# A change to a kernel

A Trainium2 kernel in raw Bass. Each change is traced through the code before it is run; then its result is given, and at the end why.

## The inputs

From the reference program:

~~~python
kernel_name = 'mk_conv_seq_d2_conv_nchw256_r2_6fe9de'
~~~

The reference program's inputs, by name, type and shape:

~~~text
x: float32 [8, 128, 32, 32]
L0_conv_norm_w: float32 [128]
L0_conv_norm_b: float32 [128]
L0_conv_wq: float32 [128, 128]
L0_conv_bq: float32 [128]
L0_conv_wk: float32 [128, 128]
L0_conv_bk: float32 [128]
L0_conv_wv: float32 [128, 128]
L0_conv_bv: float32 [128]
L0_conv_wp: float32 [128, 128]
L0_conv_bp: float32 [128]
L1_conv_w1: float32 [49, 32]
L1_conv_b1: float32 [32]
L1_conv_w2: float32 [32, 3]
L1_conv_b2: float32 [3]
L1_conv_wr: float32 [128, 128]
~~~

## The kernel

This version passes the check below. Parts that the changes do not touch are left out, as marked.

~~~python
from contextlib import ExitStack
import numpy as np
import concourse.bass as bass
from concourse import mybir
F32 = mybir.dt.float32
F32R = mybir.dt.float32r
ALU = mybir.AluOpType
ACT = mybir.ActivationFunctionType
AX = mybir.AxisListType
B, C, SIDE = 8, 128, 32
N = SIDE * SIDE
P = 128
HALF = 512
TILES = N // P
GROUPS = 16
GN_EPS = 1e-6
SCALE = float(C) ** -0.5
# ... lines 18 to 42 left out
T_END = T_COS + N
# ... lines 44 to 65 left out
def halves(t):
# ... lines 67 to 69 left out
    hi = short(t)
    return hi, short(t - hi)
def thirds(t, hi, lo):
    t[0:NF], t[K_MID:K_MID + NF], t[K_LO:K_LO + NF] = hi, lo, hi
def shape_tables():
# ... lines 75 to 83 left out
    for a in range(-r, r + 1):
# ... lines 85 to 88 left out
        o.append(z.T @ (dft.conj().T @ wrapped @ dft) @ z)
# ... lines 90 to 111 left out
    for c in range(2):
        for hl in range(16):
            for a in range(NZ):
                for q in range(NZ):
                    v = z[16 * c + hl, a]
                    syn[hl * NZ + q, T_PR + c * P + a * NZ + q] = v
                    for half in (0, LO):
                        syn[half + a * NZ + q, T_EX + c * CH + hl * NZ + q] = -v
# ... lines 120 to 132 left out
    for i, (a, b) in enumerate(taps):
# ... lines 134 to 146 left out
def attention_filter_kernel(nc, x, norm_w, norm_b, wq, bq, wk, bk, wv, bv, wp, bp, w1, b1, w2, b2,
                            wr, xt, anh, anl, syh, syl, gam, misc, out):
    x_v = x.rearrange("b c h w -> b c (h w)")
    out_v = out.rearrange("b c h w -> c b (h w)")
    with ExitStack() as ctx:
        def sb(name, shape, dt=F32):
            return ctx.enter_context(nc.sbuf_tensor(name, shape, dt))
        def sem(name):
            return ctx.enter_context(nc.semaphore(name))
        X = sb("X", [P, B * N])
        T = sb("T", [P, N])
        XTF = sb("XTF", [P, N])
        HNH, HNL = sb("HNH", [P, N], F32R), sb("HNL", [P, N], F32R)
        QK = sb("QK", [P, 4 * N], F32R)
        QH, QL, KH, KL = (QK[:, i * N:(i + 1) * N] for i in range(4))
        VH, VL = sb("VH", [P, TILES, P], F32R), sb("VL", [P, TILES, P], F32R)
        E = sb("E", [P, 4 * N])
        ETH = sb("ETH", [P, 2 * TILES * HALF], F32R)
        ETL = sb("ETL", [P, 2 * TILES * HALF], F32R)
        XTH, XTL = sb("XTH", [P, TILES, P], F32R), sb("XTL", [P, TILES, P], F32R)
        R = sb("R", [P, B * UR])
        ANH, ANL = sb("ANH", [P, UW], F32R), sb("ANL", [P, UW], F32R)
        MISC = sb("MISC", [P, M_END])
        WRAW = E[:, 0:5 * P].rearrange("p (i c) -> p i c", i=5)
        WT = E[:, 5 * P:9 * P].rearrange("p (i c) -> p i c", i=4)
        WPT = E[:, 9 * P:10 * P]
        WH, WL = sb("WH", [P, 4, P], F32R), sb("WL", [P, 4, P], F32R)
        VEC = sb("VEC", [P, 6])
# ... lines 175 to 180 stand in the diff
        GA, GB = sb("GA", [P, 1]), sb("GB", [P, 1])
        GAO = sb("GAO", [P, 1])
        MINUS_HALF, ONE = sb("MINUS_HALF", [P, 1]), sb("ONE", [P, 1])
        HALF_POWER = sb("HALF_POWER", [P, 1])
        UNUSED = sb("UNUSED", [P, 1])
        NMX, RS, RI = sb("NMX", [P, 2]), sb("RS", [P, 4]), sb("RI", [P, 4])
        W1, B1, W2 = sb("W1", [NK, HID]), sb("B1", [HID, 1]), sb("W2", [HID, 3])
        B2 = sb("B2", [NK, 3])
        C25, W1S, HIDV = sb("C25", [NF, B]), sb("W1S", [NF, HID]), sb("HIDV", [HID, B])
        ML = sb("ML", [NK, ML_END, B])
# ... lines 191 to 193 left out
        def images(k):
            return slice(BATCHES[k][0], BATCHES[k][0] + BATCHES[k][1])
        K = sb("K", [NK, B])
        K3 = sb("K3", [K_ROWS, 2 * B], F32R)
        PS = ctx.enter_context(nc.psum_tensor("PS", [P, 8 * HALF], F32))
        eye = MISC[:, M_EYE:M_EYE + P]
        avg = MISC[:, M_AVG:M_AVG + P]
        QI, KI, VI, RI_ = 0, 1, 2, 3
        def s_bank(t):
            return PS[:, (t % 2) * N:(t % 2 + 1) * N]
        def bank(i, n=HALF, parts=P):
            return PS[0:parts, i * HALF:i * HALF + n]
        ET_BANK, PV_BANK, MISC_BANK = 4, 6, 7
# ... lines 207 to 212 stand in the diff
        def carve(n):
            a = at[0]
            at[0] += n
            return ETH[:, a:a + n], ETL[:, a:a + n]
        SYH, SYL = carve(T_END)
        SYL = SYL[:, 0:T_COS]
        RTH, RTL = carve(4 * P)
        V3 = carve(P)[0]
        KB = carve(P)[0]
# ... lines 222 to 227 stand in the diff
        R3S = XTF[0:NK, 4 * P:5 * P]
        G3S = XTF[0:NK, 7 * P:8 * P]
        GC = XTF[0:CH, 5 * P:5 * P + B * 4 * NZ]
# ... lines 231 to 237 stand in the diff
            p_s v_mx a_exp v_ri g_scl p_tr a_hi v_lo
            p_pv v_x1 g_x1 p_xt a_xh v_xl p_u a_ur
            g_m2 g_mag p_c25 v_c25 p_hid v_hid p_par v_par v_ml v_n2 g_nr a_lam v_ex a_ex p_sum v_k
            p_k3 a_k3 v_k3 g_g3z p_g v_g
# ... lines 242 to 245 left out
        def passes(hi1, lo1, hi2, lo2):
            return ((hi1, hi2), (hi1, lo2), (lo1, hi2))
# ... lines 248 to 257 left out
        def is_later(n):
            return not isinstance(n, int) or n > 0
        @block.sync
        def _(sp):
# ... lines 262 to 264 left out
            sp.wait_ge(s["d_vec"], 16 * 6)
# ... lines 266 to 271 left out
            for b in range(1, B):
                sp.dma_start(X[:, b * N:(b + 1) * N], x_v[b]).then_inc(s["d_xs"], 16)
# ... lines 274 to 277 left out
            with sp.Fori(0, B - 1) as b:
                sp.wait_ge(s["v_o"], 2 * b + 2)
                sp.dma_start(out_v[:, bass.ds(b, 1), :], X[:, bass.ds(b * N, N)])\
                    .then_inc(s["d_out"], 16)
            for h in range(2):
                half = slice(h * HALF, (h + 1) * HALF)
                sp.wait_ge(s["v_o"], 2 * (B - 1) + h + 1)
                sp.dma_start(out_v[:, B - 1, half], X[:, (B - 1) * N + h * HALF:][:, 0:HALF])\
# ... lines 286 to 288 left out
        def _(pe):
            def mm(o, a, b_, start, stop):
                return pe.matmul(o, a, b_, start=start, stop=stop)
            pe.wait_ge(s["d_misc"], 16)
            def group_norm_mean(n, bk_):
                pe.wait_ge(s["v_st"], 3 * n + 3)
                mm(bank(bk_)[:, GN1_AT:GN1_AT + 1], avg, MV[:, 0:1], True, True)\
                    .then_inc(s["p_gn1"], 1)
            def group_norm_variance(n, bk_):
                pe.wait_ge(s["v_gn"], 6 * n + 2)
                mm(bank(bk_)[:, GN2_AT:GN2_AT + 1], avg, GD[:], True, True).then_inc(s["p_gn2"], 1)
            group_norm_mean(0, PV_BANK)
            pe.wait_ge(s["d_w"], 16 * 3)
            pe.wait_ge(s["d_w2"], 16 * 2)
            for slot, i in enumerate((0, 1, 3, 4)):
                ins = pe.transpose(bank(MISC_BANK)[:, slot * P:(slot + 1) * P], WRAW[:, i, :], eye)
            ins.then_inc(s["p_wt"], 1)
            group_norm_variance(0, PV_BANK)
            pe.wait_ge(s["v_wpt"], 1)
            pe.wait_ge(s["v_gn"], 3)
            pe.wait_ge(s["d_vec"], 16 * 6)
            mm(bank(PV_BANK)[:, 0:P], WRAW[:, 2, :], WPT, True, True)
# ... lines 311 to 323 stand in the diff
                                                      HNH[:, h * HALF:(h + 1) * HALF],
# ... lines 325 to 337 stand in the diff
                                 r[:, h * HALF:(h + 1) * HALF], n == 0, n == 2)
                ins.then_inc(s["p_s"], 1)
            def transposes(b, t):
                pe.wait_ge(s["g_scl"], TILES * b + t + 1)
                for k in range(2):
                    if is_later(b) or t > 0:
                        pe.wait_ge(s["v_lo"], 2 * (TILES * b + t) + k - 1)
                    for j in range(4):
                        c0 = (t % 4) * N + (4 * k + j) * P
                        ins = pe.transpose(bank(ET_BANK + k)[:, j * P:(j + 1) * P],
                                           E[:, c0:c0 + P], eye)
                    ins.then_inc(s["p_tr"], 1)
            def values(b, h, c, pv=PV_BANK):
                if c == 0:
                    pe.wait_ge(s["v_lo"], 16 * b + 8 * h + 8)
                    if pv == PV_BANK and (is_later(b) or h > 0):
# ... lines 354 to 358 left out
                for j in (2 * c, 2 * c + 1):
                    e0 = (h * TILES + j) * HALF
                    for n, (a, r) in enumerate(passes(VH[:, j, :], VL[:, j, :],
                                                      ETH[:, e0:e0 + HALF], ETL[:, e0:e0 + HALF])):
                        ins = mm(bank(pv), a, r, j == 0 and n == 0, j == TILES - 1 and n == 2)
# ... lines 364 to 367 left out
            def out_project(p, h, nxt):
                pe.wait_ge(s["v_ol"], 2 * p + h + 1)
                if h == 0:
                    if is_later(p):
                        pe.wait_ge(s["a_ur"], p)
                else:
                    pe.wait_ge(s["v_xl"], 2 * p + 1)
                    if nxt:
                        pe.wait_ge(s["v_gn"], 6 * p + 15)
                d_ = slice(h * HALF, (h + 1) * HALF)
                for n, (a, r) in enumerate(passes(WH[:, VI, :], WL[:, VI, :],
                                                  HNH[:, d_], HNL[:, d_])):
                    ins = mm(bank(MISC_BANK), a, r, n == 0, n == 2)
                ins.then_inc(s["p_op"], 1)
            def x1_transposes(p, h):
                pe.wait_ge(s["v_x1"], 2 * p + h + 1)
                for j in range(4):
                    c0 = h * HALF + j * P
                    ins = pe.transpose(bank(MISC_BANK)[:, j * P:(j + 1) * P], T[:, c0:c0 + P], eye)
                ins.then_inc(s["p_xt"], 1)
            def features(t, o):
                start, width, at = ana_cols(t)
                cols = slice(start, start + width)
                for n, (a, r) in enumerate(passes(XTH[:, t, :], XTL[:, t, :],
# ... lines 392 to 401 left out
            def rt(n):
                pe.wait_ge(s["g_rst"], 2 * n + 2)
                if is_later(n):
# ... lines 405 to 407 left out
                for i, c in enumerate((1, 2, 3, 0)):
# ... lines 409 to 411 left out
            def r3(n, after_mix=True):
# ... lines 413 to 417 left out
                for c in range(2):
                    w = slice(T_PR + c * P, T_PR + (c + 1) * P)
                    d_ = slice((2 + c) * P, (3 + c) * P)
                    for a, r in passes(SYH[0:CH, w], SYL[0:CH, w], RTH[0:CH, d_], RTL[0:CH, d_]):
                        ins = mm(bank(5)[:, 0:P], a, r, m == 0, m == 5)
                        m += 1
                ins.then_inc(s["p_r3"], 1)
            def v3(n):
                pe.wait_ge(s["a_r3"], n + 1)
                pe.wait_ge(s["a_g3s"], n + 1)
                mm(bank(5)[:, P:2 * P], G3S, R3S, True, True).then_inc(s["p_v3"], 1)
            def vt(n):
                pe.wait_ge(s["v_gl"], n + 1)
                for i in range(4):
                    d_ = slice(i * P, (i + 1) * P)
                    g = slice(i * CH, (i + 1) * CH)
                    jobs = list(passes(GH[0:CH, g], GL[0:CH, g], RTH[0:CH, d_], RTL[0:CH, d_]))
                    if i >= 2:
                        if i == 2:
                            pe.wait_ge(s["v_v3l"], n + 1)
                        w = slice(T_EX + (i - 2) * CH, T_EX + (i - 1) * CH)
                        jobs += [(SYH[:, w], V3), (SYL[0:NK, w], V3[0:NK, :])]
                    for m, (a, r) in enumerate(jobs):
                        ins = mm(bank(6)[0:CH, d_], a, r, m == 0, m == len(jobs) - 1)
                ins.then_inc(s["p_vt"], 1)
            def khat(n, h):
# ... lines 444 to 446 left out
                if is_later(n):
                    pe.wait_ge(s["a_kh2"], 2 * n + h - 1)
                w = slice(T_COS + h * HALF, T_COS + (h + 1) * HALF)
                mm(bank(2 + h), KB[0:K_ROWS, :], SYH[0:K_ROWS, w], True, True)\
                    .then_inc(s["p_kh"], 1)
            def z(b, h):
# ... lines 453 to 456 left out
                d_ = slice((2 + h) * P, (3 + h) * P)
                for a, r in passes(VTH[0:CH, d_], VTL[0:CH, d_], SYH[0:CH, T_U2:T_U2 + HALF],
                                   SYL[0:CH, T_U2:T_U2 + HALF]):
                    jobs.append((bank(h), a, r))
                w = slice(T_U1 + h * 256, T_U1 + (h + 1) * 256)
                grid = bank(h).rearrange("c (h w) -> c h w", w=SIDE)
                for i in range(2):
                    d_ = slice(i * P, (i + 1) * P)
                    for a, r in passes(VTH[0:CH, d_], VTL[0:CH, d_], SYH[0:CH, w], SYL[0:CH, w]):
                        jobs.append((grid[:, :, 16 * i:16 * (i + 1)], a,
                                     r.rearrange("c (h w) -> c h w", w=16)))
                for m, (o, a, r) in enumerate(jobs):
                    ins = mm(o, a, r, m == 0, m == len(jobs) - 1)
                ins.then_inc(s["p_z"], 1)
            def mix(b, h, last=False):
# ... lines 472 to 475 left out
                if is_later(b):
                    pe.wait_ge(s["v_o"], 2 * b + h - 1)
                d_ = slice(h * HALF, (h + 1) * HALF)
                for m, (a, r) in enumerate(passes(WH[:, RI_, :], WL[:, RI_, :],
                                                  ZH[:, d_], ZL[:, d_])):
                    ins = mm(bank(MIX_BANK[h]), a, r, m == 0, m == 2)
                ins.then_inc(s["p_o"], 1)
# ... lines 483 to 491 stand in the diff
                    if cur:
                        if t >= 2:
                            pe.wait_ge(s["a_exp"], TILES * b + t - 1)
                        scores(b, t)
# ... lines 496 to 508 left out
                        if t == 3:
                            values(p, 1, 1)
                            x1_transposes(p, 0)
                        if t == 4:
                            values(p, 1, 2)
# ... lines 514 to 519 stand in the diff
                    if t == 4:
                        if prev:
                            pe.wait_ge(s["v_xl"], 2 * p + 1)
                        if cur:
                            group_norm_bias(b)
                        if nxt:
                            group_norm_mean(b + 1, MISC_BANK)
                        elif cur:
# ... lines 528 to 532 left out
                    if t == 6:
# ... lines 534 to 537 left out
                        if cur:
                            if not prev:
                                pe.wait_ge(s["v_w1s"], 1)
                            values(b, 0, 0)
                    if t == 7:
                        if prev:
                            x1_transposes(p, 1)
                        if cur:
# ... lines 546 to 551 stand in the diff
                    project(b + 1, KI, "p_k", N)
                if prev:
                    analysis(p)
            def centre(k):
                pe.wait_ge(s["g_mag"], k + 1)
                o = bank(BATCHES[k][2])
                for i, b in enumerate(range(B)[images(k)]):
                    ins = mm(o[0:NF, i:i + 1], R[:, b * UR + UO + 2 * CH + NF:b * UR + UO + UA],
                             MISC[:, M_MEAN:M_MEAN + 1], True, True)
                ins.then_inc(s["p_c25"], 1)
            def hidden(k):
                _, n, at_, _, _ = BATCHES[k]
                pe.wait_ge(s["v_c25"], k + 1)
                mm(bank(at_)[0:HID, HID_AT:HID_AT + n], W1S[:], C25[:, images(k)], True, True)\
                    .then_inc(s["p_hid"], 1)
            def parameters(k):
                _, n, at_, _, _ = BATCHES[k]
                pe.wait_ge(s["v_hid"], k + 1)
                for j in range(3):
                    ins = mm(bank(at_)[0:NK, PAR_AT + j * n:PAR_AT + (j + 1) * n],
# ... lines 572 to 574 left out
            def kernel_sum(k):
                _, n, _, at_, _ = BATCHES[k]
                pe.wait_ge(s["a_ex"], k + 1)
                mm(bank(at_)[0:NK, SUM_AT:SUM_AT + n], MISC[0:NK, M_ONES:M_ONES + NK],
                   ML[:, ML_K, images(k)], True, True).then_inc(s["p_sum"], 1)
            def kernel_thirds(k):
                _, n, _, at_, _ = BATCHES[k]
                pe.wait_ge(s["v_k"], k + 1)
                for g, w in enumerate((M_SEL, M_SELT)):
                    ins = mm(bank(at_)[0:K_ROWS, K3_AT + g * n:K3_AT + (g + 1) * n],
                             MISC[0:NK, w:w + K_ROWS], K[:, images(k)], True, True)
                ins.then_inc(s["p_k3"], 1)
            def borders(k, part):
# ... lines 588 to 593 left out
                for i in range(BORDER_PARTS[part], BORDER_PARTS[part + 1]):
                    if i < 2 * NZ:
                        ins = mm(bank(at_)[0:CH, g_at + i * 2 * n:g_at + (i + 1) * 2 * n],
                                 GAMR[:, i * CH:(i + 1) * CH], k3, True, True)
                    else:
                        c = i - 2 * NZ
                        ins = mm(bank(at_)[0:NK, G3_AT + c * n:G3_AT + (c + 1) * n],
# ... lines 601 to 638 left out
            def step(i, more):
# ... lines 640 to 643 left out
                if more:
                    r3(i + 1, after_mix=is_later(i))
# ... lines 646 to 675 left out
                    pe.wait_ge(s["v_k3"], 2)
                if i == 3:
                    pe.wait_ge(s["v_g"], 6)
                mix(i, 1, last=more == 0)
# ... lines 680 to 686 stand in the diff
                act.dma_start(VEC[:, i:i + 1], v.rearrange("(c a) -> c a", a=1))\
                    .then_inc(s["d_vec"], 16)
# ... lines 689 to 698 stand in the diff
            def value_hi(b, k, prev):
                act.wait_ge(s["d_xt"], 16 * b + 16)
                if prev and k == 0:
                    act.wait_ge(s["p_vf"], b)
                if prev and k == 1:
                    act.wait_ge(s["p_pv"], 2 * b)
                act.activation(VH[:, 4 * k:4 * k + 4, :], xt_half(k), ACT.Copy)\
                    .then_inc(s["a_vh"], 1)
            def out_hi(p, h, pv=PV_BANK):
                act.wait_ge(s["p_pv"], 2 * p + h + 1)
# ... lines 709 to 723 stand in the diff
                               bias=NMX[:, t % 2:t % 2 + 1],
                               accum_out=RS[:, t % 4:t % 4 + 1]).then_inc(s["a_exp"], 1)
            def et_hi(b, t):
                h, i = t // 4, t % 4
                et = ETH[:, :].rearrange("p (h j n) -> p h j n", h=2, j=TILES)
                for k in range(2):
                    act.wait_ge(s["p_tr"], 2 * (TILES * b + t) + k + 1)
                    act.activation(et[:, h, 4 * k:4 * k + 4, i * P:(i + 1) * P],
                                   bank(ET_BANK + k).rearrange("p (j n) -> p j n", j=4),
                                   ACT.Copy).then_inc(s["a_hi"], 1)
            def misc_hi(dst, done, n, out_sem):
                act.wait_ge(s[done], n)
                act.activation(dst, bank(MISC_BANK).rearrange("p (j n) -> p j n", j=4), ACT.Copy)\
                    .then_inc(s[out_sem], 1)
            def k_hi(n):
# ... lines 739 to 743 left out
                act.activation(KB[0:K_ROWS, :], K3[:, col:col + 1].bitcast(F32)
                               .broadcast_to([K_ROWS, P]), ACT.Copy).then_inc(s["a_kbh"], 1)
            def g_hi(n):
                act.wait_ge(s["v_gf"], n + 1)
                if is_later(n):
                    act.wait_ge(s["p_vt"], n)
                act.activation(GH[0:CH, :], GF[0:CH, :], ACT.Copy).then_inc(s["a_gh"], 1)
            def khat_copy(n, h):
                act.wait_ge(s["p_kh"], 2 * n + h + 1)
                if is_later(n):
                    act.wait_ge(s["g_kx"], 2 * n + h - 1)
                act.activation(KHAT[:, h * HALF:(h + 1) * HALF], bank(2 + h), ACT.Copy)\
                    .then_inc(s["a_kh2"], 1)
            def copy(dst, src, done, n, out_sem):
                act.wait_ge(s[done], n)
                act.activation(dst, src, ACT.Copy).then_inc(s[out_sem], 1)
            def z_hi(b, h):
                d_ = slice(h * HALF, (h + 1) * HALF)
                copy(ZH[:, d_], ZF[:, d_], "v_z", 2 * b + h + 1, "a_zh")
# ... lines 763 to 766 left out
            def g3_copy(n):
# ... lines 768 to 771 left out
                act.activation(G3S.rearrange("p (s c) -> p s c", s=2)[:, :, 0:NK],
                               G3C[:, n * NK:(n + 1) * NK].rearrange("p (s c) -> p s c", s=1)
                               .broadcast_to([NK, 2, NK]), ACT.Copy).then_inc(s["a_g3s"], 1)
            def v3_hi(n):
                copy(V3, bank(5)[:, P:2 * P], "p_v3", n + 1, "a_v3h")
            def vt_hi(n):
                copy(VTH[0:CH, :], bank(6, HALF, CH), "p_vt", n + 1, "a_vth")
# ... lines 779 to 787 stand in the diff
                    if cur and t >= 2:
                        et_hi(b, t - 2)
                    if prev and t == 1:
                        et_hi(p, 7)
# ... lines 792 to 807 left out
                if nxt:
                    project_hi(QH, 0, BQS[:, 0:1], "p_q", "a_qh", b + 1)
                    project_hi(KH, N, VEC[:, 3:4], "p_k", "a_kh", b + 1)
# ... lines 811 to 814 left out
            def features_copy(p, at_):
                act.wait_ge(s["p_u"], p + 1)
                act.activation(R[:, bass.ds(p * UR, UR)], bank(at_, UR), ACT.Copy)\
# ... lines 818 to 822 left out
            def kernel_exp(k):
                act.wait_ge(s["v_ex"], k + 1)
                act.activation(ML[:, ML_K, images(k)], ML[:, ML_E, images(k)], ACT.Exp,
                               scale=-1.0).then_inc(s["a_ex"], 1)
            def thirds_hi(k):
                b0, n, _, at_, _ = BATCHES[k]
                act.wait_ge(s["p_k3"], k + 1)
                act.activation(K3[:, 2 * b0:2 * (b0 + n)],
                               bank(at_)[0:K_ROWS, K3_AT:K3_AT + 2 * n], ACT.Copy)\
# ... lines 832 to 883 left out
        def _(dve):
            TT, TS, STT = dve.tensor_tensor, dve.tensor_scalar, dve.scalar_tensor_tensor
            def stats(n):
                for h in range(2):
                    dve.bn_stats(STAT[:, 6 * h:6 * h + 6], X[:, bass.ds(n * N + h * HALF, HALF)])\
                        .then_inc(s["v_st"], 1)
                dve.wait_ge(s["v_st"], 3 * n + 2)
            def stats_end():
                dve.bn_aggr(MV[:], STAT[:]).then_inc(s["v_st"], 1)
            def group_norm_a(n, bk_):
                dve.wait_ge(s["p_gn1"], n + 1)
                TT(GM[:], bank(bk_)[:, GN1_AT:GN1_AT + 1], MV[:, 0:1], ALU.subtract)\
                    .then_inc(s["v_gn"], 1)
                dve.wait_ge(s["v_gn"], 6 * n + 1)
                TS(GD[:], GM[:], GM[:, 0:1], MV[:, 1:2], ALU.mult, ALU.add)\
                    .then_inc(s["v_gn"], 1)
            def group_norm_b(n, bk_):
                dve.wait_ge(s["p_gn2"], n + 1)
                TS(GS[:], bank(bk_)[:, GN2_AT:GN2_AT + 1], GN_EPS, None, ALU.add)\
                    .then_inc(s["v_gn"], 1)
            def group_norm_c(n):
                if is_later(n):
                    dve.wait_ge(s["v_gao"], n)
                    dve.wait_ge(s["p_bv"], n)
                dve.wait_ge(s["g_gn"], n + 1)
                TS(GA[:], GD[:], VEC[:, 0:1], None, ALU.mult).then_inc(s["v_gn"], 1)
                dve.wait_ge(s["v_gn"], 6 * n + 4)
                TS(GS[:], GM[:], MV[:, 0:1], GA[:, 0:1], ALU.add, ALU.mult)\
                    .then_inc(s["v_gn"], 1)
                dve.wait_ge(s["v_gn"], 6 * n + 5)
                TS(GB[:], GS[:], -1.0, VEC[:, 1:2], ALU.mult, ALU.add).then_inc(s["v_gn"], 1)
                dve.wait_ge(s["v_gn"], 6 * n + 6)
            def bias_of(n):
# ... lines 917 to 955 stand in the diff
                    dve.wait_ge(s[done], 2 * b + h + 1)
# ... lines 957 to 962 stand in the diff
                    .then_inc(s["v_mx"], 1)
            def row_sum(b, t):
                dve.wait_ge(s["a_exp"], TILES * b + t + 1)
                dve.reciprocal(RI[:, t % 4:t % 4 + 1], RS[:, t % 4:t % 4 + 1])\
                    .then_inc(s["v_ri"], 1)
            def et_lo(b, t):
                h, i = t // 4, t % 4
                etl, eth = (e[:, :].rearrange("p (h j n) -> p h j n", h=2, j=TILES)
                            for e in (ETL, ETH))
                for k in range(2):
                    dve.wait_ge(s["a_hi"], 2 * (TILES * b + t) + k + 1)
                    part = (slice(None), h, slice(4 * k, 4 * k + 4), slice(i * P, (i + 1) * P))
                    TT(etl[part], bank(ET_BANK + k).rearrange("p (j n) -> p j n", j=4),
                       eth[part].bitcast(F32), ALU.subtract).then_inc(s["v_lo"], 1)
            def misc_lo(lo, hi, done, n, out_sem):
                dve.wait_ge(s[done], n)
                TT(lo, bank(MISC_BANK).rearrange("p (j n) -> p j n", j=4), hi.bitcast(F32),
                   ALU.subtract).then_inc(s[out_sem], 1)
            def out_lo(p, h, pv=PV_BANK):
                d_ = slice(h * HALF, (h + 1) * HALF)
                dve.wait_ge(s["a_oh"], 2 * p + h + 1)
                STT(out=HNL[:, d_], in0=bank(pv), scalar=GAO[:, 0:1],
                    in1=HNH[:, d_].bitcast(F32), op0=ALU.mult, op1=ALU.subtract)\
                    .then_inc(s["v_ol"], 1)
            def residual(p, h):
# ... lines 988 to 990 left out
                STT(out=T[:, h * HALF:(h + 1) * HALF], in0=bank(MISC_BANK),
                    scalar=BV[:, bass.ds(p, 1)], in1=X[:, bass.ds(p * N + h * HALF, HALF)],
                    op0=ALU.add, op1=ALU.add).then_inc(s["v_x1"], 1)
            def lo(dst, full, hi, done, n, out_sem):
                dve.wait_ge(s[done], n)
                TT(dst, full, hi.bitcast(F32), ALU.subtract).then_inc(s[out_sem], 1)
            def g_full(n):
                if is_later(n):
                    dve.wait_ge(s["v_gl"], n)
                gc = GC[:, bass.ds(n * 4 * NZ, 4 * NZ)]
                TT(GF[0:CH, :].rearrange("p (c w q) -> p c w q", c=4, w=16),
                   gc.rearrange("p (c a q) -> p c a q", c=4, a=1).broadcast_to([CH, 4, 16, NZ]),
                   MISC[0:CH, M_MASK:M_MASK + 16].rearrange("p (c w q) -> p c w q", c=1, q=1)
                   .broadcast_to([CH, 4, 16, NZ]), ALU.mult).then_inc(s["v_gf"], 1)
# ... lines 1005 to 1013 left out
            def z_sum(b, h):
                d_ = slice(h * HALF, (h + 1) * HALF)
                dve.wait_ge(s["p_z"], 2 * b + h + 1)
                dve.wait_ge(s["g_kx"], 2 * b + h + 1)
                if is_later(b):
                    dve.wait_ge(s["g_zl"], 2 * b + h - 1)
                TT(ZF[:, d_], bank(h), KX[:, d_], ALU.add).then_inc(s["v_z"], 1)
            def z_lo_last(h):
                d_ = slice(h * HALF, (h + 1) * HALF)
                lo(ZL[:, d_], ZF[:, d_], ZH[:, d_], "a_zh", 2 * (B - 1) + h + 1, "v_zl")
            def result(b, h):
                dve.wait_ge(s["p_o"], 2 * b + h + 1)
                xs = X[:, bass.ds(b * N + h * HALF, HALF)]
                TT(xs, bank(MIX_BANK[h]), xs, ALU.add).then_inc(s["v_o"], 1)
# ... lines 1028 to 1035 stand in the diff
                    if prev and t == 4:
                        misc_lo(XTL[:, 0:4, :], XTH[:, 0:4, :], "a_xh", 2 * p + 1, "v_xl")
                    if cur and t == 6:
                        if prev:
                            dve.wait_ge(s["v_ol"], 2 * b)
                        dve.tensor_copy(GAO[:], GA[:]).then_inc(s["v_gao"], 1)
# ... lines 1042 to 1045 left out
                    if nxt and t == 6:
                        group_norm_c(b + 1)
# ... lines 1048 to 1053 left out
                    if nxt and t == 2:
                        dve.wait_ge(s["d_xs"], 16 * (B - 1))
                        stats(b + 1)
                    if nxt and t == 5:
                        group_norm_b(b + 1, MISC_BANK)
# ... lines 1059 to 1080 left out
                    if not prev and t == 3:
                        dve.wait_ge(s["p_w1s"], 1)
                        dve.tensor_copy(W1S[:], bank(PV_BANK)[0:NF, W1S_AT:W1S_AT + HID])\
                            .then_inc(s["v_w1s"], 1)
# ... lines 1085 to 1096 left out
                if nxt:
                    project_lo(QL, QH, 0, BQS[:, 0:1], "a_qh", "v_ql", b + 1)
                    project_lo(KL, KH, N, VEC[:, 3:4], "a_kh", "v_kl", b + 1)
# ... lines 1100 to 1109 left out
            def hidden_copy(k):
                _, n, at_, _, _ = BATCHES[k]
                dve.wait_ge(s["p_hid"], k + 1)
                TS(HIDV[:, images(k)], bank(at_)[0:HID, HID_AT:HID_AT + n], B1[:, 0:1], 0.0,
                   ALU.add, ALU.max).then_inc(s["v_hid"], 1)
            of = [0]
            def m(i, n=1):
                return ML[:, i:i + n, images(of[0])]
            def wide(i, n):
                return m(i).broadcast_to([NK, n, BATCHES[of[0]][1]])
            def params(k):
                _, n, at_, _, _ = BATCHES[k]
                of[0] = k
                dve.wait_ge(s["p_par"], k + 1)
                for j, row in enumerate((ML_P, ML_P + 1, ML_P2)):
                    ins = TS(m(row), bank(at_)[0:NK, PAR_AT + j * n:PAR_AT + (j + 1) * n]
                             .rearrange("p (a b) -> p a b", a=1), B2[:, j:j + 1], None, ALU.add)
# ... lines 1127 to 1131 left out
            def mlp_size(k):
                of[0] = k
                small(STT(out=m(ML_ABS, 2), in0=m(ML_P, 2), scalar=-1.0, in1=m(ML_P, 2),
                          op0=ALU.mult, op1=ALU.max))
                settle()
                small(TT(m(ML_BIG), m(ML_ABS), m(ML_ABS + 1), ALU.max))
                settle()
                small(TS(m(ML_TINY), m(ML_BIG), 1e-36, None, ALU.is_lt))
                small(TS(m(ML_RB), m(ML_BIG), 1e-36, None, ALU.max))
# ... lines 1141 to 1143 left out
            def mlp_norm(k):
                of[0] = k
                small(TT(m(ML_S, 4), m(ML_P, 4), wide(ML_RB, 4), ALU.mult))
                settle()
                p1 = ML[:, ML_S + 1:ML_S + 4:2, images(k)]
                small(TT(p1, p1, wide(ML_TINY, 2), ALU.add))
                settle()
                small(TT(m(ML_SQ, 2), m(ML_S, 2), m(ML_S, 2), ALU.mult))
                settle()
                TT(m(ML_N2), m(ML_SQ), m(ML_SQ + 1), ALU.add).then_inc(s["v_n2"], 1)
            def mlp_sign(k):
                of[0] = k
                small(TS(m(ML_GE), m(ML_S + 1), 0.0, None, ALU.is_lt))
                small(TS(m(ML_GE + 1), m(ML_S + 1), 0.0, None, ALU.is_ge))
                small(TS(m(ML_SGN), m(ML_S), 0.0, None, ALU.is_ge))
                settle()
                small(TS(m(ML_SGN), m(ML_SGN), 2.0, -1.0, ALU.mult, ALU.add))
                settle()
            def mlp_angle(k):
                of[0] = k
                dve.wait_ge(s["g_nr"], k + 1)
                small(TT(m(ML_M), m(ML_A + 1), m(ML_NR), ALU.add))
                settle()
                small(TT(m(ML_D), m(ML_M), m(ML_A), ALU.subtract))
                small(TT(m(ML_NN), m(ML_M), m(ML_M), ALU.mult))
                settle()
                small(TT(m(ML_SC, 2), m(ML_GE, 2), wide(ML_D, 2), ALU.mult))
                small(TT(m(ML_NN), m(ML_NN), m(ML_SQ), ALU.add))
# ... lines 1172 to 1177 left out
            def mlp_axes(k):
# ... lines 1179 to 1184 left out
                small(STT(out=m(ML_UV), in0=m(ML_SC + 1), scalar=y_, in1=m(ML_UV), op0=ALU.mult,
                          op1=ALU.subtract))
                small(STT(out=m(ML_UV + 1), in0=m(ML_SC), scalar=y_, in1=m(ML_UV + 1),
                          op0=ALU.mult, op1=ALU.add))
                small(dve.reciprocal(m(ML_L2), m(ML_L2)))
                settle()
            def mlp_exponent(k):
                of[0] = k
                small(STT(out=m(ML_LAM, 2), in0=m(ML_LAM, 2), scalar=2.0, in1=m(ML_LAM, 2),
                          op0=ALU.mult, op1=ALU.mult))
                small(TT(m(ML_UV, 2), m(ML_UV, 2), m(ML_UV, 2), ALU.mult))
                settle()
                small(dve.reciprocal(m(ML_LAM, 2), m(ML_LAM, 2)))
                small(TT(m(ML_UV, 2), m(ML_UV, 2), wide(ML_RN, 2), ALU.mult))
                settle()
                small(TT(m(ML_UV, 2), m(ML_UV, 2), m(ML_LAM, 2), ALU.mult))
                settle()
                TT(m(ML_E), m(ML_UV), m(ML_UV + 1), ALU.add).then_inc(s["v_ex"], 1)
            def kernel_of(k):
                b0, n, _, at_, _ = BATCHES[k]
                of[0] = k
                dve.wait_ge(s["p_sum"], k + 1)
                small(TS(ML[:, ML_RS, images(k)], bank(at_)[0:NK, SUM_AT:SUM_AT + n], KEPS, None,
                         ALU.add))
# ... lines 1209 to 1211 left out
                TT(K[:, images(k)], ML[:, ML_K, images(k)], ML[:, ML_RS, images(k)], ALU.mult)\
# ... lines 1213 to 1302 left out
        def _(pool):
            TT = pool.tensor_tensor
            pool.memset(MINUS_HALF[:], -0.5).then_inc(s["g_one"], 1)
            pool.memset(ONE[:], 1.0).then_inc(s["g_one"], 1)
            pool.memset(HALF_POWER[:], 0.5).then_inc(s["g_half"], 1)
            pool.wait_ge(s["g_half"], 1)
            pool.memset(UNUSED[:], 0.0).then_inc(s["g_zero"], 1)
            pool.memset(GAO[:], 1.0).then_inc(s["g_x1"], 1)
            pool.wait_ge(s["g_one"], 1)
            def rstd(n):
                pool.wait_ge(s["v_gn"], 6 * n + 3)
                TT(GD[:], GS[:], MINUS_HALF[:], ALU.pow).then_inc(s["g_gn"], 1)
            def hn_lo(b):
                pool.wait_ge(s["a_hh"], b + 2)
                for h in range(2):
                    d_ = slice(h * HALF, (h + 1) * HALF)
                    TT(HNL[:, d_], XTF[:, d_], HNH[:, d_].bitcast(F32), ALU.subtract)\
                        .then_inc(s["g_hl"], 1)
            def value_lo(b, k):
# ... lines 1322 to 1328 stand in the diff
                TT(e, e, RI[:, t % 4:t % 4 + 1].broadcast_to([P, N]), ALU.mult)\
                    .then_inc(s["g_scl"], 1)
            def keep_x1(p, h):
                pool.wait_ge(s["v_x1"], 2 * p + h + 1)
                pool.tensor_copy(X[:, bass.ds(p * N + h * HALF, HALF)],
                                 T[:, h * HALF:(h + 1) * HALF]).then_inc(s["g_x1"], 1)
            def rst(n):
                if is_later(n):
# ... lines 1337 to 1344 left out
            def k_x1(n, h):
                d_ = slice(h * HALF, (h + 1) * HALF)
                pool.wait_ge(s["a_kh2"], 2 * n + h + 1)
                if is_later(n):
                    pool.wait_ge(s["v_z"], 2 * n + h - 1)
                TT(KX[:, d_], KHAT[:, d_], X[:, bass.ds(n * N + h * HALF, HALF)], ALU.mult)\
                    .then_inc(s["g_kx"], 1)
            def z_lo(b, h):
                d_ = slice(h * HALF, (h + 1) * HALF)
                pool.wait_ge(s["a_zh"], 2 * b + h + 1)
                TT(ZL[:, d_], ZF[:, d_], ZH[:, d_].bitcast(F32), ALU.subtract)\
                    .then_inc(s["g_zl"], 1)
            def image(b, cur, prev, nxt):
                p = b - 1
                for t in range(TILES):
# ... lines 1360 to 1370 left out
                    if nxt and t == 5:
                        rstd(b + 1)
                    if not nxt and t == 7:
                        root(0)
                    if cur:
                        scale(b, t)
# ... lines 1377 to 1383 left out
            def magnitude(k):
                pool.wait_ge(s["a_ur"], BATCHES[k][0] + BATCHES[k][1])
                f = FR[:, images(k), :]
                TT(f, f, f, ALU.mult).then_inc(s["g_m2"], 1)
                pool.wait_ge(s["g_m2"], 3 * k + 1)
                TT(f[:, :, 0:NF], f[:, :, 0:NF], f[:, :, NF:2 * NF], ALU.add)\
# ... lines 1390 to 1394 left out
                TT(f[:, :, NF:2 * NF], f[:, :, 0:NF],
                   HALF_POWER[:].rearrange("p (a b) -> p a b", a=1)
                   .broadcast_to([P, BATCHES[k][1], NF]), ALU.pow).then_inc(s["g_mag"], 1)
            def root(k):
                pool.wait_ge(s["v_n2"], k + 1)
                TT(ML[:, ML_NR, images(k)], ML[:, ML_N2, images(k)],
# ... lines 1401 to 1432 left out
def kernel(**inputs):
# ... lines 1434 to 1439 left out
    named = [(n, np.ascontiguousarray(inputs[n])) for n in _ORDER] \
        + [("xt", np.ascontiguousarray(tokens.reshape(B, P, N)))] + list(tables.items())
# ... lines 1442 to 1449 left out
~~~

## The check

Each version is built for the chip and then run in the instruction-level simulator with its race detector on. The run must end, and the outputs must be finite and agree with the reference within bounds. A version can fail by a data race, a semaphore race, a deadlock, NaN or inf, wrong values, a read of memory that it has not written, or a refusal by the build. The simulator fills memory that was never written with NaN and refuses most reads of bytes that still belong to an earlier tile.

## Change 1, to the kernel above

~~~diff
--- before.py
+++ after.py
@@ -175,6 +175,7 @@
         WVF = sb("WVF", [P, P])
         BQS, BVP = sb("BQS", [P, 1]), sb("BVP", [P, 1])
         BV = sb("BV", [P, B])
+        BQK0 = sb("BQK0", [P, 2])
         STAT = sb("STAT", [P, 12])
         MV = sb("MV", [P, 2])
         GM, GD, GS = sb("GM", [P, 1]), sb("GD", [P, 1]), sb("GS", [P, 1])
@@ -207,6 +208,7 @@
         PAR_AT, SUM_AT, K3_AT, HID_AT = 32, 64, 96, 120
         G_AT, G3_AT = 128, 192
         GN1_AT, GN2_AT, GN3_AT, W1S_AT = 256, 288, 304, 320
+        BQK_AT = 384
         LAST_PV_BANK, LAST_U_BANK = 0, 1
         MIX_BANK = (5, 7)
         at = [0]
@@ -222,6 +224,7 @@
         GH, GL = carve(4 * CH)
         VTH, VTL = carve(4 * P)
         ZH, ZL = carve(N)
+        W0H, W0L = (e[:, 0:2 * P].rearrange("p (i c) -> p i c", i=2) for e in (ETH, ETL))
         GAMR, GAM3R = QK[0:K_ROWS, 0:GAM], QK[0:K_ROWS, GAM:GAM + NK * NK]
         KHAT, KX, ZF, GF = E[:, 0:N], E[:, N:2 * N], E[:, 2 * N:3 * N], E[:, 3 * N:3 * N + 4 * CH]
         RST = XTF[:, 0:4 * P]
@@ -231,7 +234,7 @@
         G3C = E[0:NK, 3 * N + 4 * CH:3 * N + 4 * CH + B * NK]
         names = """
             d_x0 d_xs d_xt d_w d_w2 d_vec d_misc d_ana d_syn d_mlp d_gam d_out
-            g_one g_half g_zero p_wt v_wpt v_wt p_bvp v_bvp v_bqs a_wh v_wl p_w1s v_w1s a_root
+            d_x0b g_x0l v_wvf p_gb v_bq0 v_wl0 a_wh0 g_one g_half g_zero p_wt v_wpt v_wt p_bvp v_bvp v_bqs a_wh v_wl p_w1s v_w1s a_root
             v_st p_gn1 p_gn2 v_gn g_gn v_t a_hh v_hl g_hl
             p_q a_qh v_ql p_k a_kh v_kl p_vf a_vh g_vl
             a_oh v_ol p_op p_bv v_bv v_gao
@@ -311,13 +314,13 @@
             mm(bank(PV_BANK)[:, P:P + 1], WPT, VEC[:, 4:5], True, True).then_inc(s["p_bvp"], 1)
             def group_norm_bias(n):
                 pe.wait_ge(s["v_gn"], 6 * n + 6)
+                if not is_later(n):
+                    pe.wait_ge(s["v_wvf"], 1)
                 mm(bank(MISC_BANK)[:, GN3_AT:GN3_AT + 1], WVF[:], GB[:], True, True)\
                     .then_inc(s["p_bv"], 1)
             def project(of, w, done, base):
                 for h in range(2):
-                    if base == 0 and not is_later(of):
-                        pe.wait_ge(s["v_hl"], h + 1)
-                    elif base == 0:
+                    if base == 0:
                         pe.wait_ge(s["g_hl"], 2 * of + h - 1)
                     o = PS[:, base + h * HALF:base + (h + 1) * HALF]
                     for n, (a, r) in enumerate(passes(WH[:, w, :], WL[:, w, :],
@@ -325,13 +328,36 @@
                                                       HNL[:, h * HALF:(h + 1) * HALF])):
                         ins = mm(o, a, r, n == 0, n == 2)
                     ins.then_inc(s[done], 1)
+            def project_first(w, done, base, h):
+                bk_ = base + h * HALF
+                d_ = slice(h * HALF, (h + 1) * HALF)
+                pe.wait_ge(s["a_wh0"], 1)
+                pe.wait_ge(s["a_hh"], h + 1)
+                for n, (a, r) in enumerate(passes(W0H[:, w, :], W0L[:, w, :],
+                                                  HNH[:, d_], HNL[:, d_])):
+                    if n == 1:
+                        pe.wait_ge(s["g_x0l"], h + 1)
+                    if n == 2:
+                        pe.wait_ge(s["v_wl0"], w + 1)
+                    ins = mm(PS[:, bk_:bk_ + HALF], a, r, n == 0, n == 2)
+                ins.then_inc(s[done], 1)
+            def bias_first():
+                pe.wait_ge(s["v_gn"], 6)
+                for w in (QI, KI):
+                    ins = mm(bank(ET_BANK + 1)[:, BQK_AT + w:BQK_AT + w + 1], WT[:, w, :], GB[:],
+                             True, True)
+                ins.then_inc(s["p_gb"], 1)
             def scores(b, t):
                 q0 = slice(t * P, (t + 1) * P)
                 for n, (a, r) in enumerate(passes(QH[:, q0], QL[:, q0], KH, KL)):
-                    if t == 0 and n == 0:
+                    if t == 0 and n == 0 and not is_later(b):
+                        pe.wait_ge(s["v_kl"], 2)
+                    elif t == 0 and n == 0:
                         pe.wait_ge(s["v_ql"], 2 * b + 2)
                         pe.wait_ge(s["a_kh"], 2 * b + 2)
-                    if t == 0 and n == 1:
+                    if t == 1 and n == 0 and not is_later(b):
+                        pe.wait_ge(s["v_ql"], 2)
+                    if t == 0 and n == 1 and is_later(b):
                         pe.wait_ge(s["v_kl"], 2 * b + 2)
                     for h in range(2):
                         ins = mm(s_bank(t)[:, h * HALF:(h + 1) * HALF], a,
@@ -483,9 +509,11 @@
             def image(b, cur, prev, nxt):
                 p = b - 1
                 if not prev:
-                    pe.wait_ge(s["v_wl"], 1)
-                    project(0, QI, "p_q", 0)
-                    project(0, KI, "p_k", N)
+                    project_first(QI, "p_q", N, 0)
+                    bias_first()
+                    project_first(KI, "p_k", 0, 0)
+                    project_first(KI, "p_k", 0, 1)
+                    project_first(QI, "p_q", N, 1)
                 for t in range(TILES):
                     if prev and t == 0:
                         values(p, 0, 2)
@@ -514,6 +542,7 @@
                     else:
                         if t == 3:
                             pe.wait_ge(s["d_mlp"], 16 * 4)
+                            pe.wait_ge(s["v_bvp"], 1)
                             mm(bank(PV_BANK)[0:NF, W1S_AT:W1S_AT + HID],
                                MISC[0:NK, M_SEL:M_SEL + NF], W1[:], True, True)\
                                 .then_inc(s["p_w1s"], 1)
@@ -546,6 +575,8 @@
                             values(b, 0, 1)
                 transposes(b, 6)
                 if nxt:
+                    if not prev:
+                        pe.wait_ge(s["v_wl"], 1)
                     pe.wait_ge(s["a_exp"], TILES * b + TILES - 1)
                     project(b + 1, QI, "p_q", 0)
                     pe.wait_ge(s["a_exp"], TILES * b + TILES)
@@ -680,7 +711,8 @@
             synthesis(step)
         @block.scalar
         def _(act):
-            act.dma_start(X[:, 0:N], x_v[0]).then_inc(s["d_x0"], 16)
+            for done, half in (("d_x0", slice(0, HALF)), ("d_x0b", slice(HALF, N))):
+                act.dma_start(X[:, half], x_v[0][:, half]).then_inc(s[done], 16)
             for i, w in ((3, wp), (2, wv)):
                 act.dma_start(WRAW[:, i, :], w).then_inc(s["d_w2"], 16)
             for i, v in enumerate((norm_w, norm_b, bq, bk, bv, bp)):
@@ -689,10 +721,8 @@
             act.wait_ge(s["g_one"], 2)
             act.wait_ge(s["g_zero"], 1)
             act.activation(UNUSED[:], ONE[:], ACT.Exp).then_inc(s["a_root"], 1)
-            act.wait_ge(s["v_wt"], 4)
-            act.activation(WH[:], WT, ACT.Copy).then_inc(s["a_wh"], 1)
             def hn_hi(b, prev):
-                act.wait_ge(s["v_t"], b + 2)
+                act.wait_ge(s["v_t"], b + 1)
                 if prev:
                     act.wait_ge(s["p_op"], 2 * b - 2)
                 act.activation(HNH[:], XTF[:], ACT.Copy).then_inc(s["a_hh"], 1)
@@ -709,15 +739,26 @@
                 act.activation(HNH[:, h * HALF:(h + 1) * HALF], bank(pv), ACT.Identity,
                                scale=GAO[:, 0:1]).then_inc(s["a_oh"], 1)
             for h in range(2):
-                act.wait_ge(s["v_t"], h + 1)
-                act.activation(HNH[:, h * HALF:(h + 1) * HALF], T[:, h * HALF:(h + 1) * HALF],
+                act.wait_ge(s["d_x0b" if h else "d_x0"], 16)
+                act.activation(HNH[:, h * HALF:(h + 1) * HALF], X[:, h * HALF:(h + 1) * HALF],
                                ACT.Copy).then_inc(s["a_hh"], 1)
+            act.wait_ge(s["v_wt"], 2)
+            act.wait_ge(s["v_gn"], 4)
+            act.activation(W0H, WT[:, 0:2, :], ACT.Identity, scale=GA[:, 0:1])\
+                .then_inc(s["a_wh0"], 1)
+            act.wait_ge(s["v_wt"], 4)
+            act.activation(WH[:], WT, ACT.Copy).then_inc(s["a_wh"], 1)
             def project_hi(dst, base, bias, done, out_sem, b):
                 for h in range(2):
                     act.wait_ge(s[done], 2 * b + h + 1)
                     act.activation(dst[:, h * HALF:(h + 1) * HALF],
                                    PS[:, base + h * HALF:base + (h + 1) * HALF], ACT.Identity,
                                    bias=bias).then_inc(s[out_sem], 1)
+            def project_hi_first(dst, base, i, done, out_sem, h):
+                act.wait_ge(s[done], h + 1)
+                act.activation(dst[:, h * HALF:(h + 1) * HALF],
+                               PS[:, base + h * HALF:base + (h + 1) * HALF], ACT.Identity,
+                               bias=BQK0[:, i:i + 1]).then_inc(s[out_sem], 1)
             def exp(b, t):
                 act.wait_ge(s["v_mx"], TILES * b + t + 1)
                 act.activation(E[:, (t % 4) * N:(t % 4 + 1) * N], s_bank(t), ACT.Exp,
@@ -779,9 +820,11 @@
             def image(b, cur, prev, nxt):
                 p = b - 1
                 if not prev:
-                    act.wait_ge(s["v_bqs"], 1)
-                    project_hi(QH, 0, BQS[:, 0:1], "p_q", "a_qh", b)
-                    project_hi(KH, N, VEC[:, 3:4], "p_k", "a_kh", b)
+                    act.wait_ge(s["v_bq0"], 2)
+                    project_hi_first(QH, N, 0, "p_q", "a_qh", 0)
+                    project_hi_first(KH, 0, 1, "p_k", "a_kh", 0)
+                    project_hi_first(KH, 0, 1, "p_k", "a_kh", 1)
+                    project_hi_first(QH, N, 0, "p_q", "a_qh", 1)
                 for t in range(TILES):
                     if prev and t == 4:
                         misc_hi(XTH[:, 0:4, :], "p_xt", 2 * p + 1, "a_xh")
@@ -917,39 +960,45 @@
                 dve.wait_ge(s["p_bv"], n + 1)
                 TT(BV[:, n:n + 1] if isinstance(n, int) else BV[:, bass.ds(n, 1)],
                    bank(MISC_BANK)[:, GN3_AT:GN3_AT + 1], BVP[:], ALU.add).then_inc(s["v_bv"], 1)
-            dve.wait_ge(s["d_x0"], 16)
-            stats(0)
+            for h in range(2):
+                dve.wait_ge(s["d_x0b" if h else "d_x0"], 16)
+                dve.bn_stats(STAT[:, 6 * h:6 * h + 6], X[:, h * HALF:(h + 1) * HALF])\
+                    .then_inc(s["v_st"], 1)
+            dve.wait_ge(s["v_st"], 2)
             stats_end()
             group_norm_a(0, PV_BANK)
             dve.wait_ge(s["p_wt"], 1)
             mb = bank(MISC_BANK)
             dve.tensor_copy(WPT, mb[:, 2 * P:3 * P]).then_inc(s["v_wpt"], 1)
+            group_norm_b(0, PV_BANK)
             TS(WT[:, QI, :], mb[:, 0:P], SCALE, None, ALU.mult).then_inc(s["v_wt"], 1)
             dve.tensor_copy(WT[:, KI, :], mb[:, P:2 * P]).then_inc(s["v_wt"], 1)
+            dve.wait_ge(s["d_vec"], 16 * 6)
+            group_norm_c(0)
+            dve.wait_ge(s["a_wh0"], 1)
+            for i in range(2):
+                STT(out=W0L[:, i, :], in0=WT[:, i, :], scalar=GA[:, 0:1],
+                    in1=W0H[:, i, :].bitcast(F32), op0=ALU.mult, op1=ALU.subtract)\
+                    .then_inc(s["v_wl0"], 1)
             dve.tensor_copy(WT[:, RI_, :], mb[:, 3 * P:4 * P]).then_inc(s["v_wt"], 1)
-            group_norm_b(0, PV_BANK)
             dve.wait_ge(s["p_bvp"], 1)
             dve.tensor_copy(WT[:, VI, :], bank(PV_BANK)[:, 0:P]).then_inc(s["v_wt"], 1)
-            dve.tensor_copy(WVF[:], bank(PV_BANK)[:, 0:P])
-            dve.wait_ge(s["d_vec"], 16 * 6)
+            TS(BQS[:], VEC[:, 2:3], SCALE, None, ALU.mult).then_inc(s["v_bqs"], 1)
+            dve.wait_ge(s["v_bqs"], 1)
+            dve.wait_ge(s["p_gb"], 1)
+            for i, b_ in enumerate((BQS[:], VEC[:, 3:4])):
+                TT(BQK0[:, i:i + 1], bank(ET_BANK + 1)[:, BQK_AT + i:BQK_AT + i + 1], b_, ALU.add)\
+                    .then_inc(s["v_bq0"], 1)
+            dve.tensor_copy(WVF[:], bank(PV_BANK)[:, 0:P]).then_inc(s["v_wvf"], 1)
             TT(BVP[:], bank(PV_BANK)[:, P:P + 1], VEC[:, 5:6], ALU.add).then_inc(s["v_bvp"], 1)
-            TS(BQS[:], VEC[:, 2:3], SCALE, None, ALU.mult).then_inc(s["v_bqs"], 1)
-            group_norm_c(0)
+            def weights_lo():
+                dve.wait_ge(s["a_wh"], 1)
+                TT(WL[:], WT, WH[:].bitcast(F32), ALU.subtract).then_inc(s["v_wl"], 1)
+                dve.wait_ge(s["v_bvp"], 1)
             def hn(b):
                 dve.wait_ge(s["g_vl"], 2 * b)
                 TS(XTF[:], X[:, bass.ds(b * N, N)], GA[:], GB[:],
                    ALU.mult, ALU.add).then_inc(s["v_t"], 1)
-            for h in range(2):
-                d_ = slice(h * HALF, (h + 1) * HALF)
-                TS(T[:, d_], X[:, d_], GA[:], GB[:], ALU.mult, ALU.add).then_inc(s["v_t"], 1)
-            dve.wait_ge(s["a_wh"], 1)
-            TT(WL[:], WT, WH[:].bitcast(F32), ALU.subtract).then_inc(s["v_wl"], 1)
-            for h in range(2):
-                d_ = slice(h * HALF, (h + 1) * HALF)
-                dve.wait_ge(s["a_hh"], h + 1)
-                TT(HNL[:, d_], T[:, d_], HNH[:, d_].bitcast(F32), ALU.subtract)\
-                    .then_inc(s["v_hl"], 1)
-            dve.wait_ge(s["v_bvp"], 1)
             def project_lo(dst, hi, base, bias, done, out_sem, b):
                 for h in range(2):
                     d_ = slice(h * HALF, (h + 1) * HALF)
@@ -957,6 +1006,12 @@
                     STT(out=dst[:, d_], in0=PS[:, base + h * HALF:base + (h + 1) * HALF],
                         scalar=bias, in1=hi[:, d_].bitcast(F32), op0=ALU.add, op1=ALU.subtract)\
                         .then_inc(s[out_sem], 1)
+            def project_lo_first(dst, hi, base, i, done, out_sem, h):
+                d_ = slice(h * HALF, (h + 1) * HALF)
+                dve.wait_ge(s[done], h + 1)
+                STT(out=dst[:, d_], in0=PS[:, base + h * HALF:base + (h + 1) * HALF],
+                    scalar=BQK0[:, i:i + 1], in1=hi[:, d_].bitcast(F32), op0=ALU.add,
+                    op1=ALU.subtract).then_inc(s[out_sem], 1)
             def row_max(b, t):
                 dve.wait_ge(s["p_s"], TILES * b + t + 1)
                 dve.tensor_reduce(NMX[:, t % 2:t % 2 + 1], s_bank(t), AX.X, ALU.max, negate=True)\
@@ -1028,8 +1083,12 @@
             def image(b, cur, prev, nxt):
                 p = b - 1
                 if not prev:
-                    project_lo(QL, QH, 0, BQS[:, 0:1], "a_qh", "v_ql", b)
-                    project_lo(KL, KH, N, VEC[:, 3:4], "a_kh", "v_kl", b)
+                    dve.wait_ge(s["v_bq0"], 2)
+                    project_lo_first(QL, QH, N, 0, "a_qh", "v_ql", 0)
+                    project_lo_first(KL, KH, 0, 1, "a_kh", "v_kl", 0)
+                    project_lo_first(KL, KH, 0, 1, "a_kh", "v_kl", 1)
+                    project_lo_first(QL, QH, N, 0, "a_qh", "v_ql", 1)
+                    weights_lo()
                 for t in range(TILES):
                     if prev and t == 3:
                         residual(p, 0)
@@ -1322,7 +1381,13 @@
                 pool.wait_ge(s["a_vh"], 2 * b + k + 1)
                 TT(VL[:, 4 * k:4 * k + 4, :], xt_half(k),
                    VH[:, 4 * k:4 * k + 4, :].bitcast(F32), ALU.subtract).then_inc(s["g_vl"], 1)
-            rstd(0)
+            for h in range(2):
+                d_ = slice(h * HALF, (h + 1) * HALF)
+                pool.wait_ge(s["a_hh"], h + 1)
+                TT(HNL[:, d_], X[:, d_], HNH[:, d_].bitcast(F32), ALU.subtract)\
+                    .then_inc(s["g_x0l"], 1)
+                if h == 0:
+                    rstd(0)
             def scale(b, t):
                 pool.wait_ge(s["v_ri"], TILES * b + t + 1)
                 e = E[:, (t % 4) * N:(t % 4 + 1) * N]
~~~

### Trace

1. The hunks, in order.
- Adds BQK0 [128,2] in SBUF.
- Adds BQK_AT = 384, a column offset in a PSUM bank.
- W0H/W0L view the first 256 columns of ETH/ETL.
- Adds semaphores d_x0b, g_x0l, v_wvf, p_gb, v_bq0, v_wl0 and a_wh0.
- PE: `group_norm_bias` gains a v_wvf wait. `project` loses its first-image branch. `project_first` and `bias_first` are new, and the `scores` waits change for image 0.
- PE `image`: image 0 projects Q into banks 2,3 and K into banks 0,1. There is a v_bvp wait before the W1S matmul and a v_wl wait before the next projections.
- ACT: X[0] loads in two DMAs. The WH copy moves later. `hn_hi` waits `v_t, b + 1` instead of `b + 2`. HNH comes from raw X, W0H = WT*GA, and `project_hi_first` is added.
- DVE: statistics per half and a reordered prologue with W0L and BQK0. Both T writes with v_t and both v_hl writes are removed. `project_lo_first` and `weights_lo` are added.
- Pool: HNL = X - HNH with g_x0l, and rstd(0) goes between the halves.

2. X halves. ACT waits d_x0 or d_x0b at 16 before its copy of each half, and DVE waits the same before each `bn_stats`. Each DMA has its own semaphore. Pool reads X and HNH after a_hh 1 or 2, which follow those waits. These reads are covered.

3. Prologue counts of v_gn: GM=1, GD=2, GS=3, GA=4, GS=5, GB=6. ACT reads GA for W0H after `v_gn, 4` and `v_wt, 2`, and the first two v_wt increments are QI and KI. PE reads GB after `v_gn, 6`. DVE reads WT and GA for W0L after `a_wh0, 1`, which implies both, and `group_norm_c` itself ends on a wait for 6. Pool's rstd(0) overwrites GD after v_gn 3, which follows p_gn2, PE's last read of GD. Ordered.

4. Can the prologue lock up? PE reaches p_bvp after v_wpt, v_gn 3 and d_vec. Then `project_first(QI, ..., 0)` needs a_wh0, a_hh 1, g_x0l 1 and v_wl0 1. DVE posts v_wl0 before it waits p_bvp, and waits p_gb only after that. Pool's rstd(0) needs v_gn 3, and its first HNL half needs only a_hh 1. K needs v_wl0 2, also posted before p_bvp. No cycle arises here.

5. PSUM banks. BQK goes to bank 5, columns 384 and 385. DVE reads it after p_gb, and the next PE write to bank 5 is `transposes(0, 0)`, behind g_scl and therefore behind DVE's later row maximum. Bank 6 receives WPT products after v_gn 3, so its column at GN2_AT has been read. DVE's late reads for WVF and BVP precede v_bvp, which the W1S matmul now awaits. No collision is found.

6. Do scores(0,0) overwrite K while it is being read? They write banks 0,1 after `v_kl, 2`. The DVE order is QL half 0, KL 0, KL 1, QL 1, and each waits for ACT's matching hi copy. So v_kl 2 covers both readers of banks 0,1 and also the first half of QL, which is all scores(0,0) to scores(0,3) need. scores(0,1) writes banks 2,3 after `v_ql, 2`, which covers the Q readers. Closed.

7. W0H against et_hi(0,0), whose j=0 block is ETH columns 0..127. ACT waits p_tr 1, posted by a PE transpose issued after all `project_first` matmuls. The Trainium skill states matmuls complete in program order, so the last reads are over. ETL is written later, after a_hi. WT in E[:, 640:1152] is overwritten by exp(0,0) and exp(0,1). ACT's WH copy precedes them, and DVE's `weights_lo` precedes the row_max that posts v_mx. Ordered.

8. WVF is read by PE in `group_norm_bias(0)` after v_wvf 1. BVP and BQS are written before their uses, and BQK0 is read after v_bq0 2. WL is read by PE in image 0's next projections after v_wl 1, and WH is complete because WL waited for it. These are covered.

9. The removed v_t increments. Before the change, the line `TS(T[:, d_], ...).then_inc(s["v_t"], 1)`, run for both halves, gave 2, and each `hn` adds 1. What does `b` mean in `hn_hi`? Its calls are among the left-out lines, so the index is taken from its companions. `hn(b)` reads X at `b * N` and waits g_vl 2*b, the value_lo count of images 0..b-1, so b is the image normalised, first 1. `project` for image 1 waits g_hl 1 and 2, the two increments of the first `hn_lo`. `hn_lo(b)` waits `a_hh, b + 2`: a_hh is 2 from the prologue and 3 after the first `hn_hi`, so its b is 1 too.

10. Does `hn_hi` use the same index? Its old wait was `v_t, b + 2`. With b = 1 that is 3, exactly 2 + 1, the first `hn`. With b = 0 it would be 2, met by the prologue alone, and ACT would read XTF unordered with DVE's write, which the passing code cannot contain. The p_op wait of `2 * b - 2` agrees: while image 1 is current and image 2 is prepared it gives 2, both output projections of image 0, whose readers of HNH must finish. So `hn_hi` is called with the image being prepared.

11. Count after the change. The prologue adds 0 to v_t. hn(1) makes it 1, hn(2) makes it 2, and hn(b) makes it b. `hn_hi(1)` waits for `b + 1` = 2. A middle case, image 4, would find 4 and wait for 5, and the last, image 7, finds 7 and waits for 8. The printed subtraction is one, while two increments were removed. No other v_t increment is printed.

12. Can hn(2) come first and release ACT? hn(2) belongs to image 1 on DVE. DVE must first finish image 0, whose tail runs `project_lo(QL, QH, 0, ..., "a_qh", "v_ql", 1)` and waits a_qh 3. ACT posts that in `project_hi(..., b + 1)`, after `hn_hi(1)`. PE's project(1) also waits for g_hl, which Pool posts after a_hh 3, again from `hn_hi(1)`. ACT waits on DVE, and DVE waits on ACT.

13. Weighing. The aliases and banks of the new first-image path are ordered by printed waits, so no earlier race is seen. The v_t count is short by one on every schedule at the first prepared image. The left-out call sites are the only uncertainty, and the old constants fix their index. The forecast is that the run stops in image 0 with ACT waiting for v_t 2 while it stays at 1.

Verdict before the run: it deadlocks (chance of passing: 5 in 100).

### Result

The version deadlocked.

~~~text
DeadlockException: Deadlock detected!
simulate(): machine quiescent with 44 timeline(s) still parked — deadlock:
  core 0 I-1865: parked on SemWait { wait: SyncWait { sync_type: semaphore, id: 138, ant_name: Some("v_t"), wait_mode: sem_ge_imm, wait_value: Some(2), wait_reg: None }, receive_overhead_ns: 8 }
  core 0 I-2501: parked on SemWait { wait: SyncWait { sync_type: semaphore, id: 163, ant_name: Some("a_hi"), wait_mode: sem_ge_imm, wait_value: Some(11), wait_reg: None }, receive_overhead_ns: 7 }
[cut]
~~~

## Trying a fix

Steps 9 to 12 found this fault. The first timeline in the cut message waits for v_t 2, which is `b + 1` in `hn_hi` for image 1. With the prologue adding nothing, `hn(b)` leaves v_t at b, so the wait has to be `b`.

~~~diff
--- before.py
+++ after.py
@@ -723,5 +723,5 @@
             act.activation(UNUSED[:], ONE[:], ACT.Exp).then_inc(s["a_root"], 1)
             def hn_hi(b, prev):
-                act.wait_ge(s["v_t"], b + 1)
+                act.wait_ge(s["v_t"], b)
                 if prev:
                     act.wait_ge(s["p_op"], 2 * b - 2)
~~~

Image 1 now waits for v_t 1 and image 7 for v_t 7, each posted by the `hn` that writes XTF for that image, so no read of XTF comes early. The a_hi 11 wait, the sixth tile's first half, is then fed by ACT. What remains is a fault that the stop hid, such as a left-out wait on v_t or d_x0; the printed waits cover the new buffers, so a pass is likely. Chance of passing: 88 in 100.

The patched version passed the check.

The run confirms that waiting for `b` ends the deadlock and that the whole change passes with it; the patched version was not run on a chip. The patch cures the fault: ACT still waits for the `hn` that writes the XTF it reads, with no order added beyond that, and nothing of the change is given up. The printed lines show no second wait on `v_t`. The new first-image hunks passed together, so no single one is proven alone.

## Why change 1 failed

A cumulative wait should count the prologue's increments plus those of the producer calls it needs: a lower count can pass before the data is written unless other waits order it, and a higher one hangs when the extra increment sits behind the waiter. The rule comes from the code's counts. Before the change `b + 2` met it, with the two prologue halves as the 2, so XTF was read only after its own write. The awaited increment sits behind the waiter, so a chip would hang too. The Trainium skill's page on debugging hangs lists unsatisfiable semaphore waits among the causes.

The trace in hindsight. The forecast was right, and step 11 decided it: two increments removed, one subtracted from the wait. Steps 9 and 10 inferred the index of `hn` and `hn_hi` around left-out call sites, and the run of the patched version bears it out. The cycle of step 12 through `a_qh` 3 holds; the printed `a_hi` 11 shows a shorter one, with DVE likely stopped earlier, in `et_lo(0, 5)`. The pass of the patched version supports the closings in steps 2 to 8 in the simulator only.

To carry over. When a change removes prologue increments of a semaphore that a per-image wait counts cumulatively, recount the value after the first producer call and compare it with the first wait; an offset that falls by the number of increments removed keeps the old order, and one that falls by less deadlocks where the extra increment sits behind the wait.
